# A change to a kernel

A Trainium2 kernel in Tile. Each change is traced through the code before it is run; then its result is given, and at the end why.

## The inputs

From the reference program:

~~~python
kernel_name = 'mk_conv_preact_d4_conv_nchw64_d9e0af'
~~~

The reference program's inputs, by name, type and shape:

~~~text
x: float32 [16, 64, 128, 128]
L0_conv_conv_w: float32 [64, 64]
L2_conv_W: float32 [64, 64, 3, 3]
L2_conv_b: float32 [64]
L3_conv_w_bin: float32 [64, 64, 3, 3]
L3_conv_w1x1: float32 [64, 64, 1, 1]
L3_conv_b1x1: float32 [64]
L3_conv_gamma: float32 [64]
L3_conv_beta: float32 [64]
~~~

## The kernel

This version passes the check below.

~~~python
from collections import deque
from contextlib import ExitStack
import numpy as np
import concourse.bass as bass
import concourse.tile as tile
from concourse import mybir
from concourse._compat import with_exitstack
F32 = mybir.dt.float32
AF = mybir.ActivationFunctionType
ALU = mybir.AluOpType
AX = mybir.AxisListType
B, C, H, W = 16, 64, 128, 128
P = 128
HW = H * W
HH = H // 2
NP = H // 2
R = 8
NS = HH // R
EARLY = 3
CP = 4
GN_EPS = 1e-5
BN_EPS = 1e-5
TO_SLOTS = [(0, 0, 1, 0), (0, 1, 0, 0), (0, 1, 1, 1), (1, 0, 0, 1), (1, 0, 1, 2), (1, 1, 0, 2)]
TO_PAIRS = [(0, 0, 0, 1), (0, 0, 1, 0), (0, 1, 0, 0), (1, 0, 1, 2), (1, 1, 0, 2), (1, 1, 1, 1)]
PLANE = NP * W
def single(table, n):
    for o in range(2):
        planes = [i for m, i, half, _ in table if (m, half) == (n, o)]
        if len(planes) == 1:
            return o, planes[0]
NAMES = [("I", P), ("same", P), ("hsame", P), ("gavg", P), ("gmean", P), ("bnavg", P), ("Id", C), ("q", 1),
         ("keep0", 1), ("keep1", 1), ("left", 1), ("right", 1), ("I3", 3 * P), ("lower", 1), ("upper", 1)]
AT = {}
K_END = 0
for _n, _w in NAMES:
    AT[_n] = (K_END, K_END + _w)
    K_END += _w
class InOrder:
    def __init__(self, tc, engine):
        self.tc, self.engine = tc, engine
    def __getattr__(self, name):
        call = getattr(self.engine, name)
        def ordered(*args, **kwargs):
            return self.tc.keep_in_program_order(call(*args, **kwargs))
        return ordered
def constants():
    k = np.zeros((P, K_END), np.float32)
    p = np.arange(P)
    ch = p % C
    def put(name, a):
        k[:, AT[name][0]:AT[name][1]] = a
    same = ch[:, None] == ch[None, :]
    pair = ch[:, None] // 2 == ch[None, :] // 2
    put("I", np.eye(P))
    put("same", same)
    put("hsame", 0.5 * same)
    put("gavg", 0.25 * pair)
    put("gmean", pair / (2.0 * HW))
    put("bnavg", (ch[:, None] == (p // 2)[None, :]) / (B * HW))
    put("Id", ch[:, None] == np.arange(C)[None, :])
    put("q", 0.25)
    put("keep0", (~((ch >= C // 4) & (ch < C // 2)))[:, None])
    put("keep1", (~(ch < C // 4))[:, None])
    left, right = ch < C // 4, (ch >= C // 4) & (ch < C // 2)
    put("left", left[:, None])
    put("right", right[:, None])
    put("I3", np.concatenate([np.eye(P) * m[:, None] for m in (left, ~left & ~right, right)], axis=1))
    put("lower", (p < C)[:, None])
    put("upper", (p >= C)[:, None])
    return k
@with_exitstack
def tile_kernel(ctx: ExitStack, tc: tile.TileContext, x, cw_h, w2_t, b2, wbin_t, w1_t, b1, gamma, beta, consts, out):
    nc = tc.nc
    pe, dve, act, sp, pool = (InOrder(tc, e) for e in (nc.tensor, nc.vector, nc.scalar, nc.sync, nc.gpsimd))
    PSUM = bass.MemoryType.PSUM
    cpool = ctx.enter_context(tc.tile_pool(name="cpool", bufs=1))
    dram = ctx.enter_context(tc.tile_pool(name="dram", bufs=1, space=bass.MemoryType.DRAM))
    small = ctx.enter_context(tc.tile_pool(name="small", bufs=4))
    kc = cpool.tile([P, K_END], F32, name="kc")
    def k(name):
        return kc[:, AT[name][0]:AT[name][1]]
    def const(shape, name):
        return cpool.tile(shape, F32, name=name)
    cwh = const([P, C], "cwh")
    b2_sb, b1_sb, gamma_sb, beta_sb = (const([P, 1], n) for n in ("b2_sb", "b1_sb", "gamma_sb", "beta_sb"))
    bn_sum = cpool.tile([P, B * NS], F32, name="bn_sum")
    bn_sq = cpool.tile([P, B * NS], F32, name="bn_sq")
    x2_d = [dram.tile([W + (2 * C + 1) * PLANE], F32, name=f"x2_d{b}") for b in range(B)]
    x3_d = [dram.tile([C * HW], F32, name=f"x3_d{b}") for b in range(B)]
    y_d = [dram.tile([C * HW], F32, name=f"y_d{b}") for b in range(B)]
    def flat(ap):
        return ap.rearrange("p j w -> p (j w)")
    def halves(d, h, r0, n):
        v = d[0:C * HW].rearrange("(c r) -> c r", r=HW)
        return v[:, (h * HH + r0) * W:(h * HH + r0 + n) * W]
    def pairs(d, s):
        return d.rearrange("(c j s w) -> c j s w", j=NP, s=2, w=W)[:, :, s, :]
    def planes(d, shift=0):
        return d[W + shift:W + shift + 2 * C * PLANE].rearrange("(p j w) -> p j w", j=NP, w=W)
    wpool = ctx.enter_context(tc.tile_pool(name="wpool", bufs=1))
    xin = ctx.enter_context(tc.tile_pool(name="xin", bufs=2))
    work = ctx.enter_context(tc.tile_pool(name="work", bufs=2))
    ring = ctx.enter_context(tc.tile_pool(name="ring", bufs=2))
    stp = ctx.enter_context(tc.tile_pool(name="stp", bufs=2))
    ps_two = ctx.enter_context(tc.tile_pool(name="ps_two", bufs=2, space=PSUM))
    ps_one = ctx.enter_context(tc.tile_pool(name="ps_one", bufs=1, space=PSUM))
    ps_po = ctx.enter_context(tc.tile_pool(name="ps_po", bufs=1, space=PSUM))
    ps_g = ctx.enter_context(tc.tile_pool(name="ps_g", bufs=1, space=PSUM))
    ps_sm = ctx.enter_context(tc.tile_pool(name="ps_sm", bufs=1, space=PSUM))
    def sv(name, n=1):
        return small.tile([P, n], F32, tag=name, name=name)
    def cols(o):
        return slice(o * C, (o + 1) * C)
    last = [1]
    def small_product(dst, wt, src):
        for o in (1 - last[0], last[0]):
            pe.matmul(dst[cols(o)], wt[:, cols(o)], src, start=True, stop=True)
        last[0] = o
    bank = ps_sm.tile([P, 512], F32, name="bank")
    turn = [0]
    def sm(n, rows=P):
        if n > 8:
            return bank[0:rows, P:P + n]
        turn[0] = (turn[0] + 1) % 16
        return bank[0:rows, 8 * turn[0]:8 * turn[0] + n]
    xw = wpool.tile([P, W // 2, C + 1, 2], F32, name="xw")
    pool.memset(xw[:, :, C, :], 1.0)
    wb = work.tile([P, R + 1, W + 2], F32, tag="u", name="wb")
    wb = flat(wb)[0:C, 0:9 * C].rearrange("p (y x c) -> p y x c", y=3, x=3)
    w1 = work.tile([P, R, W + 2], F32, tag="e", name="w1", bufs=1)[0:C, 0, 0:C]
    sp.dma_start(kc[:, 0:P], consts[:, 0:P])
    pool.dma_start(kc[:, P:K_END], consts[:, P:K_END])
    for t, src in ((wb, wbin_t), (w1, w1_t), (cwh, cw_h)):
        pool.dma_start(t, src)
    junk = wpool.tile([P, R * W], mybir.dt.bfloat16, name="junk")
    wbd = wpool.tile([P, P], F32, name="wbd")
    pool.memset(wbd, 0.0)
    w2 = wpool.tile([P, 3, 3, P], F32, name="w2")
    w3 = wpool.tile([P, 3, 3, P], F32, name="w3")
    pool.memset(w3, 0.0)
    xh = wpool.tile([P, 3, R + 2, W + 2], F32, name="xh")
    pool.memset(xh, 0.0)
    pool.memset(w2, 0.0)
    for t, src in ((b2_sb, b2), (b1_sb, b1), (gamma_sb, gamma), (beta_sb, beta)):
        pool.dma_start(t, src)
    for slot, i, o, ky in TO_SLOTS:
        pool.dma_start(w2[i * C:(i + 1) * C, slot, :, o * C:(o + 1) * C], w2_t[:, ky])
    w0 = wpool.tile([P, P], F32, name="w0")
    pool.memset(w0, 0.0)
    diffs, twins = {}, {}
    for name in ("d2", "d3"):
        diffs[name] = wpool.tile([P, 2, CP, W + 2], F32, name=name)
        pool.memset(diffs[name], 0.0)
        twins[name] = wpool.tile([P, 2, CP, W + 2], F32, name=f"q{name}")
        pool.memset(twins[name], 0.0)
    def weights_of_layer_3():
        for ky in range(3):
            pw = sm(3 * C, rows=C).rearrange("p (k c) -> p k c", k=3)
            for kx in range(3):
                pe.matmul(pw[:, kx, :], wb[:, ky, kx, :], w1, start=True, stop=True)
            for slot, i, o, kk in TO_PAIRS:
                if kk == ky:
                    dve.tensor_copy(w3[i * C:(i + 1) * C, slot, :, o * C:(o + 1) * C], pw)
    wm = wpool.tile([P, 3, P], F32, name="wm")
    packed = {}
    def other_weights():
        for n in range(2):
            o = 1 - single(TO_SLOTS, n)[0]
            dve.tensor_copy(wm[:, :, cols(o)], w2[:, n, :, cols(o)])
        for name, w, table in (("pk2", w2, TO_SLOTS), ("pk3", w3, TO_PAIRS)):
            dve.tensor_add(w[:, 2], w[:, 0], w[:, 1])
            packed[name] = wpool.tile([P, 2, C], F32, name=name)
            for n in range(2):
                o, i = single(table, n)
                for kx, half in ((1, i), (0, 1 - i)):
                    dve.tensor_copy(
                        packed[name][half * C:(half + 1) * C, n], w[i * C:(i + 1) * C, n, kx, o * C:(o + 1) * C]
                    )
    chains = []
    def tick():
        for c in list(chains):
            if next(c, chains) is chains:
                chains.remove(c)
    def rstd(mE, eps):
        me = sv("me", 2)
        dve.tensor_copy(me, mE)
        nv = sv("nv")
        dve.scalar_tensor_tensor(nv, me[:, 0:1], me[:, 0:1], me[:, 1:2], op0=ALU.mult, op1=ALU.subtract)
        var = sv("var")
        dve.tensor_scalar(var, nv, -1.0, eps, op0=ALU.mult, op1=ALU.add)
        sd = sv("sd")
        act.activation(sd, var, AF.Sqrt)
        yield
        r0 = sv("r0")
        dve.reciprocal(r0, sd)
        e = sv("e")
        dve.scalar_tensor_tensor(e, var, r0, r0, op0=ALU.mult, op1=ALU.mult)
        dve.tensor_scalar(e, e, -0.5, 1.5, op0=ALU.mult, op1=ALU.add)
        r = sv("r")
        dve.tensor_mul(r, r0, e)
        return r, me[:, 0:1]
    def coefficients(st, put, back=None):
        s2 = sv("s2", 2)
        dve.tensor_reduce(s2, st, axis=AX.X, op=ALU.add)
        yield
        pm = sm(2)
        small_product(pm, k("gmean"), s2)
        yield
        r, mean = yield from rstd(pm, GN_EPS)
        co = sv("co", 2) if back is None else sv("co2", 6)
        dve.tensor_copy(co[:, 0:1], r)
        dve.scalar_tensor_tensor(co[:, 1:2], mean, -1.0, r, op0=ALU.mult, op1=ALU.mult)
        if back is not None:
            dve.reciprocal(co[:, 2:3], r)
            dve.tensor_mul(co[:, 3:4], co[:, 2:3], k("left"))
            dve.tensor_mul(co[:, 4:5], co[:, 2:3], k("right"))
            dve.tensor_add(co[:, 5:6], mean, back)
        put(co)
    lead = {}
    def gram_chain(b, pg):
        gs = stp.tile([P, C + 1], F32, tag="gs", name=f"gs_{b}", bufs=1)
        dve.tensor_copy(gs, pg)
        if b > 1:
            yield
        gd = sm(C + 1)
        small_product(gd, k("same"), gs)
        yield
        g = stp.tile([P, C + 1], F32, tag="g", name=f"g_{b}", bufs=1)
        dve.tensor_scalar_mul(g, gd, 1.0 / HW)
        mu = g[:, C:C + 1]
        st = sv("st0", 2)
        dve.tensor_copy(st[:, 0:1], mu)
        junk0 = stp.tile([P, C], F32, tag="junk0", name=f"junk0_{b}", bufs=1)
        dve.scalar_tensor_tensor(
            junk0, g[:, 0:C], 1.0, k("Id"), op0=ALU.mult, op1=ALU.mult, accum_out=st[:, 1:2]
        )
        if b > 1:
            yield
        pm = sm(2)
        small_product(pm, k("gavg"), st)
        yield
        r, mean = yield from rstd(pm, GN_EPS)
        vv = sv("vv", 5)
        dve.tensor_scalar_mul(vv[:, 0:1], mu, -1.0)
        dve.tensor_sub(vv[:, 1:2], mu, mean)
        dve.tensor_copy(vv[:, 2:3], mu)
        dve.tensor_sub(vv[:, 3:4], mu, mean)
        dve.tensor_scalar_mul(vv[:, 4:5], mean, -1.0)
        if b > 1:
            yield
        pr = sm(2 * P, rows=2)
        pe.matmul(pr[:, 0:P], vv[:, 0:2], k("hsame"), start=True, stop=True)
        pe.matmul(pr[:, P:2 * P], vv[:, 2:4], k("hsame"), start=True, stop=True)
        yield
        rw = stp.tile([2, 2 * P], F32, tag="rw", name=f"rw_{b}", bufs=1)
        dve.tensor_copy(rw, pr)
        if b > 1:
            yield
        pc = sm(C)
        pe.matmul(pc, rw[:, 0:P], rw[:, P:P + C], start=True, stop=True)
        yield
        cs = stp.tile([P, 2, C], F32, tag="cs", name=f"cs_{b}", bufs=1)
        for s in range(2):
            dve.tensor_add(cs[:, s, :], pc, g[:, 0:C])
        rc = stp.tile([P, C], F32, tag="rc", name=f"rc_{b}", bufs=1)
        dve.tensor_scalar(rc, cwh, r, 0.5, op0=ALU.mult, op1=ALU.mult)
        csf = cs.rearrange("p s c -> p (s c)")
        if b > 1:
            yield
        pq = sm(C)
        small_product(pq, csf, rc)
        yield
        r2 = sv("r2")
        dve.tensor_mul(r2, r, r)
        for s in range(2):
            rows = slice(s * C, (s + 1) * C)
            dve.tensor_scalar_mul(wbd[rows, rows], pq[rows], r2[rows])
        ad = stp.tile([P, C], F32, tag="ad", name=f"ad_{b}", bufs=1)
        dve.scalar_tensor_tensor(ad, pq, r2, k("Id"), op0=ALU.mult, op1=ALU.add)
        abd = stp.tile([P, P], F32, tag="abd", name=f"abd_{b}", bufs=EARLY + 3)
        dve.tensor_add(abd, wbd, k("I"))
        if b > 1:
            yield
        pd = sm(C + 3)
        small_product(pd[:, 0:C], csf, ad)
        small_product(pd[:, C:C + 2], abd, vv[:, 2:4])
        small_product(pd[:, C + 2:C + 3], wbd, vv[:, 4:5])
        yield
        pp = stp.tile([P, 2, C], F32, tag="pp", name=f"pp_{b}", bufs=1)
        for s in range(2):
            dve.tensor_mul(pp[:, s, :], pd[:, 0:C], ad)
        av = sv("av", 3)
        dve.tensor_copy(av, pd[:, C:C + 3])
        if b > 1:
            yield
        pk = sm(1)
        small_product(pk, pp.rearrange("p s c -> p (s c)"), k("q"))
        if b > 1:
            yield
        bias = sv("bias")
        dve.tensor_copy(bias, av[:, 2:3])
        st1 = sv("st1", 2)
        dve.tensor_add(st1[:, 0:1], av[:, 0:1], bias)
        t = sv("t1")
        dve.scalar_tensor_tensor(t, av[:, 1:2], av[:, 1:2], pk, op0=ALU.mult, op1=ALU.subtract)
        dve.scalar_tensor_tensor(
            st1[:, 1:2], st1[:, 0:1], st1[:, 0:1], t, op0=ALU.mult, op1=ALU.subtract
        )
        if b > 1:
            yield
        pm = sm(2)
        small_product(pm, k("gavg"), st1)
        yield
        r, mean = yield from rstd(pm, GN_EPS)
        co = stp.tile([P, 4], F32, tag="co1", name=f"co1_{b}", bufs=EARLY + 3)
        dve.tensor_copy(co[:, 0:1], r)
        dve.tensor_sub(co[:, 1:2], bias, mean)
        dve.tensor_mul(co[:, 1:2], co[:, 1:2], r)
        dve.reciprocal(co[:, 2:3], r)
        dve.tensor_copy(co[:, 3:4], mean)
        lead[b] = abd, co
    def gram_product(pg, w):
        s = w % 2
        pe.matmul(
            pg[s * C:(s + 1) * C, :], xw[:, w // 2, 0:C, s], xw[:, w // 2, :, s],
            start=(w < 2), stop=(w >= W - 2),
        )
        last[0] = s
    def rows_to_columns(b, m, t):
        act.copy(
            xw[:, :, m * C // 8:(m + 1) * C // 8, :].rearrange("p w c t -> p c w t"),
            t.rearrange("p c (w t) -> p c w t", t=2),
        )
    def first_gram():
        pg = ps_g.tile([P, CP, W], F32, tag="g", name="pg_0")[:, 0, 0:C + 1]
        src = []
        t = sv("sd")
        dve.memset(t, 1.0)
        act.activation(t, t, AF.Sqrt)
        for m in range(NS):
            t = ring.tile([P, 2, CP, W], F32, tag="x3", name=f"x_first_{m}", bufs=NS + 2)
            t = t.rearrange("p a j w -> p (a j w)")
            for h in range(2):
                sp.dma_start(t[h * C:(h + 1) * C], halves(x[0].rearrange("c h w -> (c h w)"), h, m * R, R))
            src.append(t)
        for m in range(NS + 1):
            if m < NS:
                two = ps_two.tile([P, 2, CP, W], F32, tag="two", name=f"turned_{m}").rearrange("p a j w -> p (a j) w")
                for j in range(R):
                    pe.transpose(two[:, j], src[m][:, j * P:(j + 1) * P], k("I"))
                for h, copy in ((0, dve.tensor_copy), (1, act.copy)):
                    copy(xw[:, m * R:(m + 1) * R, 0:C, h], two[:, :, h * C:(h + 1) * C])
            if m > 0:
                for w in range(2 * R * (m - 1), 2 * R * m):
                    gram_product(pg, w)
        run(Front, 0, Front.first, 0)
        rows = []
        for m in range(NS):
            t = ring.tile([P, C // 8, W], F32, tag="x3", name=f"xr_1_{m}", bufs=NS + 2)
            sp.dma_start(t, x[1].rearrange("c h w -> h c w")[:, m * C // 8:(m + 1) * C // 8, :])
            rows.append(t)
        for link, _ in enumerate(gram_chain(0, pg)):
            if link in (2, 3, 4, 5, 6, 7):
                rows_to_columns(1, link - 2, rows[link - 2])
        for m in range(6, NS):
            rows_to_columns(1, m, rows[m])
    class Gram:
        first, last = 0, NS + 1
        def __init__(self, b):
            self.b, self.xr, self.w = b, {}, 0
        def at(self, i, q):
            b = self.b
            CG = C // 8
            if i < NS:
                if q == 0 and i != 1:
                    for m in range(i + (1 if i == 2 else 2) if i else 0, min(i + 3, NS)):
                        t = xin.tile([P, CG, W], F32, tag="xr", name=f"xr_{b}_{m}", bufs=3)
                        sp.dma_start(t, x[b].rearrange("c h w -> h c w")[:, m * CG:(m + 1) * CG, :])
                        self.xr[m] = t
                if q == 3 and i > 0:
                    for m in (0, 1) if i == 1 else (i,):
                        rows_to_columns(b, m, self.xr.pop(m))
                return
            n = 4 * (i - NS) + q
            if n == 0:
                self.pg = ps_g.tile([P, CP, W], F32, tag="g", name=f"pg_{b}")[:, 0, 0:C + 1]
            for _ in range(22 if n < 4 else 20 if n < 6 else 0):
                gram_product(self.pg, self.w)
                self.w += 1
            if n == 6:
                chains.append(gram_chain(b, self.pg))
    lo, hi = slice(0, C), slice(C, P)
    coefs2, coefs3 = {}, {}
    class Front:
        first, last = -3, NS
        def __init__(self, b):
            self.b, self.xs, self.po, self.x2 = b, {}, {}, {}
            self.st = stp.tile([P, 2, NS], F32, tag="st2", name=f"st2_{b}")
        def chunk(self, i):
            return xh[:, (self.b * NS + i) % 3]
        def normalized(self, dst, src, rows=slice(0, P)):
            act.activation(dst, src, AF.Identity, bias=self.co[rows, 1:2], scale=self.co[rows, 0:1])
        def load(self, i):
            b = self.b
            t = xin.tile([P, R, W], F32, tag="x", name=f"x_{b}_{i}")
            for h in range(2):
                sp.dma_start(flat(t[h * C:(h + 1) * C]), halves(x[b].rearrange("c h w -> (c h w)"), h, i * R, R))
            self.xs[i] = t
        def mix(self, i, g):
            if self.b == i == 0:
                if g == 0:
                    self.two = ps_two.tile([P, 2, CP, W], F32, tag="two", name="po_0_0")
                po = self.two[:, g]
            else:
                po = ps_po.tile([P, CP, W], F32, tag="po", name=f"po_{self.b}_{i}_{g}")
            small_product(po, self.abd, self.xs[i][:, g * CP:(g + 1) * CP, :])
            self.po[i, g] = po
        def prepare(self, i, g):
            po = self.po[i, g]
            self.normalized(self.chunk(i)[:, 1 + g * CP:1 + (g + 1) * CP, 1:1 + W], po)
            if g == 0 and i > 0:
                self.normalized(self.chunk(i - 1)[:, R + 1, 1:1 + W], po[:, 0, :])
            if g == 1 and i + 1 < NS:
                self.normalized(self.chunk(i + 1)[:, 0, 1:1 + W], po[:, CP - 1, :])
        def at(self, i, q):
            b = self.b
            if q == 0:
                if i == -3:
                    self.xe = xin.tile([P, W], F32, tag="xe", name=f"xe_{b}", bufs=1)
                    sp.dma_start(self.xe[lo], x[b][:, HH, :])
                    sp.dma_start(self.xe[hi], x[b][:, HH - 1, :])
                    sp.dma_start(x2_d[b][0:W].rearrange("(p w) -> p w", p=1), w0[0:1, 0:W])
                if i + 3 < NS:
                    self.load(i + 3)
                if -1 <= i < NS - 1:
                    self.prepare(i + 1, 1)
                if 1 <= i:
                    self.store(i - 1)
                    act.activation(
                        junk.rearrange("p (j w) -> p j w", w=W), self.x2.pop(i - 1), AF.Square,
                        accum_out=self.st[:, 1, i - 1:i],
                    )
                if i == NS:
                    chains.append(coefficients(self.st, lambda co: coefs2.update({b: co}), b2_sb))
            if q == 1 and -2 <= i < NS - 2:
                if i == -2:
                    self.abd, self.co = lead.pop(b)
                    self.pe = ps_g.tile([P, CP, W], F32, tag="g", name=f"pe_{b}")[:, 0, :]
                    small_product(self.pe, self.abd, self.xe)
                self.mix(i + 2, 0)
            if q == 2:
                if i == -2:
                    nc.gpsimd.memset(self.chunk(0)[lo, 0, :], 0.0)
                    self.normalized(self.chunk(0)[hi, 0, 1:1 + W], self.pe[hi], hi)
                    self.pel = small.tile([P, W], F32, tag="pel", name=f"pel_{b}", bufs=1)
                    self.normalized(self.pel[lo], self.pe[lo], lo)
                if i == NS - 2:
                    nc.gpsimd.memset(self.chunk(NS - 1)[hi, R + 1, :], 0.0)
                    act.copy(self.chunk(NS - 1)[lo, R + 1, 1:1 + W], self.pel[lo])
            if 0 <= i < NS:
                self.sobel(i, q)
            if q == 2 and -2 <= i < NS - 2:
                self.prepare(i + 2, 0)
            if q == 3 and -2 <= i < NS - 2:
                self.mix(i + 2, 1)
                self.xs.pop(i + 2)
        def sobel(self, i, q):
            b = self.b
            v = self.chunk(i)
            if q == "first of 0":
                self.u = work.tile([P, R + 1, W + 2], F32, tag="u", name=f"u_{b}_{i}")
                self.e = work.tile([P, R, W + 2], F32, tag="e", name=f"e_{b}_{i}", bufs=1)
                dve.scalar_tensor_tensor(
                    self.u, v[:, 1:R + 2, :], 3.0, v[:, 0:R + 1, :], op0=ALU.mult, op1=ALU.add
                )
                dve.tensor_sub(self.e, v[:, 2:R + 2, :], v[:, 0:R, :])
            h, p = self.u[:, 0:R, :], self.e[:, :, 0:W + 1]
            gx, gy = h[:, :, 0:W], p[:, :, 0:W]
            if q == 1:
                dve.scalar_tensor_tensor(h, h, 3.0, self.u[:, 1:R + 1, :], op0=ALU.mult, op1=ALU.add)
                dve.scalar_tensor_tensor(p, self.e[:, :, 1:W + 2], 3.0, p, op0=ALU.mult, op1=ALU.add)
                dve.tensor_sub(gx, h[:, :, 2:W + 2], gx)
                dve.scalar_tensor_tensor(gy, gy, 3.0, p[:, :, 1:W + 1], op0=ALU.mult, op1=ALU.add)
            if q == "first of 2":
                act.activation(gx, gx, AF.Abs)
                act.activation(gy, gy, AF.Abs)
            if q == 2:
                dve.scalar_tensor_tensor(
                    gx, v[:, 1:1 + R, 1:1 + W], self.co[:, 2:3], gx, op0=ALU.mult, op1=ALU.add
                )
            if q == 3:
                dve.scalar_tensor_tensor(
                    gx, gy, self.co[:, 3:4], gx, op0=ALU.add, op1=ALU.add, accum_out=self.st[:, 0, i:i + 1]
                )
                self.x2[i] = gx
        def store(self, i):
            d = planes(x2_d[self.b]).rearrange("(c s) j w -> c s j w", s=2)
            for h in range(2):
                for s in range(2):
                    j0 = (h * HH + i * R) // 2
                    sp.dma_start(
                        d[:, s, j0:j0 + R // 2, :],
                        self.x2[i][h * C:(h + 1) * C].rearrange("p (j s) w -> p s j w", s=2)[:, s],
                    )
    def by_parity(t):
        v = t[:, 0:R, :].rearrange("p (j s) w -> p s j w", s=2)
        return v[:, 0], v[:, 1]
    def difference(name, n, t, m=CP):
        even, odd = by_parity(t)
        after = t[:, 1:R + 1, :].rearrange("p (j s) w -> p s j w", s=2)[:, 1]
        dve.tensor_sub(diffs[name][:, n, 0:m, 1:1 + W], (after if n else even)[:, 0:m], odd[:, 0:m])
    def taps(o, p, wts, srcs, pad=0):
        made = []
        for kx in (1, 0, 2):
            o0, o1 = (0, W) if kx == 1 else (1, W) if kx == 0 else (0, W - 1)
            for wt, src in zip(wts, srcs):
                made.append((
                    p[cols(o), :, o0:o1], wt[:, kx, cols(o)], src[:, :, o0 + kx - 1 + pad:o1 + kx - 1 + pad]
                ))
        return made
    def issue(halves):
        n = [0, 0]
        while n[0] < len(halves[0]) or n[1] < len(halves[1]):
            o = 1 - last[0]
            if n[o] == len(halves[o]):
                o = last[0]
            dst, wt, src = halves[o][n[o]]
            n[o] += 1
            pe.matmul(dst, wt, src, start=(n[o] == 1), stop=(n[o] == len(halves[o])))
            last[0] = o
    def products(p, wts, srcs):
        issue([taps(o, p, wts, srcs) for o in range(2)])
    def shared(p, wt, t, m=CP):
        products(p[:, 0:m], [wt], [by_parity(t)[1][:, 0:m]])
    def own(p, n, table, wt, name, m=CP, both=None):
        d, q, pk = diffs[name][:, n, 0:m], twins[name][:, n, 0:m], packed[f"pk{name[1]}"][:, n]
        o, _ = single(table, n)
        some = [None, None]
        some[1 - o] = taps(1 - o, p[:, 0:m], [wt[:, n] if both is None else both], [d], 1)
        some[o] = [
            (p[cols(o), 0:m], pk, q[:, :, 1:1 + W]),
            (p[cols(o), 0:m, 0:W - 1], wt[:, n, 2, cols(o)], d[:, :, 2:1 + W]),
        ]
        issue(some)
    tiles3 = {}
    class Layer2:
        first, last = -2, NS
        def __init__(self, b):
            self.b, self.v, self.whole, self.edges, self.p = b, {}, {}, {}, {}
            self.st = stp.tile([P, 2, NS], F32, tag="st3", name=f"st3_{b}")
            tiles3[b] = []
        def load(self, i):
            b = self.b
            N = (R + 1) * W + 2
            t = ring.tile([P, N], F32, tag="v2", name=f"v2_{b}_{i}", bufs=3)
            for c0, c1, shift in ((0, C // 4, 1), (C // 4, C // 2, -1), (C // 2, C, 0)):
                cut = R * W + 1 - shift
                parts = [(0, i * R, N)] if i + 1 < NS else [(0, i * R, cut), (cut, -R, N)]
                for at, j, end in parts:
                    for s in range(2):
                        first = j * W + at - 1 + shift
                        src = x2_d[b][W + first:W + first + 2 * C * PLANE].rearrange("(c s n) -> s c n", s=2, n=PLANE)
                        sp.dma_start(t[s * C + c0:s * C + c1, at:end], src[s, c0:c1, 0:end - at])
            self.v[i] = t[:, 1:N - 1].rearrange("p (j w) -> p j w", w=W)
            self.whole[i] = t
        def store(self, i):
            d, t = x3_d[self.b], tiles3[self.b][i]
            for s in range(2):
                v = pairs(d, 1)[:, i * R:(i + 1) * R, :].rearrange("c (n s) w -> c s n w", s=2)
                sp.dma_start(v[:, s], t[hi, s])
            for s in range(2):
                j = i * R + 1 + s
                m = CP if i + 1 < NS or s == 0 else CP - 1
                if j + 2 * m <= NP:
                    v = pairs(d, 0)[:, j:j + 2 * m, :].rearrange("c (n s) w -> c s n w", s=2)[:, 0]
                else:
                    v = pairs(d, 0)[:, j - 1:j - 1 + 2 * m, :].rearrange("c (n s) w -> c s n w", s=2)[:, 1]
                sp.dma_start(v, t[lo, s, 0:m])
            if i + 1 == NS:
                sp.dma_start(pairs(d, 0)[:, 0:1, :], t[lo, 1, CP - 1:CP])
        def twin(self, n):
            d, q = diffs["d2"], twins["d2"]
            _, i = single(TO_SLOTS, n)
            pool.dma_start(flat(q[cols(i), n]), flat(d[cols(i), n]))
            pool.dma_start(
                flat(q[cols(1 - i), n])[:, 1:CP * (W + 2)], flat(d[cols(i), n])[:, 0:CP * (W + 2) - 1]
            )
        def square(self, i):
            act.activation(
                junk, tiles3[self.b][i].rearrange("p s j w -> p (s j w)"), AF.Square,
                accum_out=self.st[:, 1, i:i + 1],
            )
        def at(self, i, q):
            b = self.b
            closing = i + 1 == NS
            m = CP - 1 if closing else CP
            if q == 0:
                if 1 <= i:
                    two = self.p.pop(i - 1)[0]
                    e = self.edges.pop(i - 1).rearrange("p t (m n) -> p t n m", n=2)
                    for side, w in ((0, 0), (1, W - 1)):
                        dve.tensor_add(two[:, :, :, w], two[:, :, :, w], e[:, side])
                    x3 = ring.tile([P, 2, CP, W], F32, tag="x3", name=f"x3_{b}_{i - 1}", bufs=NS + 2)
                    tiles3[b].append(x3)
                    dve.scalar_tensor_tensor(
                        x3.rearrange("p s j w -> p s (j w)"), two.rearrange("p s j w -> p s (j w)"), 1.0,
                        self.c.unsqueeze(1).to_broadcast([P, 2, CP * W]),
                        op0=ALU.mult, op1=ALU.add, accum_out=self.st[:, 0, i - 1:i],
                    )
                if 0 <= i < NS:
                    difference("d2", 0, self.v[i], m)
                    self.twin(0)
            if q == 1:
                if i == 0:
                    self.wi = stp.tile([P, 2, 3, P], F32, tag="wi", name=f"wi_{b}", bufs=1)
                    for n, base in ((0, w2[:, 2]), (1, wm)):
                        dve.scalar_tensor_tensor(
                            self.wi[:, n].rearrange("p k o -> p (k o)"), k("I3"), self.co[:, 2:3],
                            base.rearrange("p k o -> p (k o)"), op0=ALU.mult, op1=ALU.add,
                        )
                if -1 <= i < NS - 1:
                    if i == -1:
                        self.co = coefs2.pop(b)
                    t, f = self.v[i + 1], self.whole.pop(i + 1)
                    act.activation(f, f, AF.Identity, bias=self.co[:, 1:2], scale=self.co[:, 0:1])
                    e = stp.tile([P, 2, R], F32, tag="edges", name=f"edges_{b}_{i + 1}", bufs=3)
                    for side, at in ((0, 0), (1, W + 1)):
                        for rows, j in ((lo, 1), (hi, 0)):
                            n = at + j * W
                            pool.tensor_scalar_mul(
                                e[rows, side], f[rows, n:n + (R - 1) * W + 1:W], self.co[rows, 3 + side:4 + side]
                            )
                    self.edges[i + 1] = e
                    pool.tensor_scalar_mul(t[:, :, 0], t[:, :, 0], k("keep0"))
                    pool.tensor_scalar_mul(t[:, :, W - 1], t[:, :, W - 1], k("keep1"))
                if i + 2 < NS:
                    self.load(i + 2)
                if i == NS:
                    self.square(i - 1)
                    chains.append(coefficients(self.st, lambda co: coefs3.update({b: co})))
            if q == 2:
                if 0 <= i < NS:
                    t = self.v[i]
                    one = ps_one.tile([P, CP, W], F32, tag="one", name=f"one2_{b}_{i}")
                    two = ps_two.tile([P, 2, CP, W], F32, tag="two", name=f"two2_{b}_{i}")
                    self.p[i] = two, one
                    shared(one, self.wi[:, 0], t, m)
                    if closing:
                        small_product(one[:, m, :], w0, t[:, R, :])
                    both = self.wi[:, 1]
                    own(two[:, 1], 1, TO_SLOTS, w2, "d2", m, both)
                    if closing:
                        p = two[:, 1, m:CP]
                        issue([taps(0, p, [both], [t[:, R:R + 1, :]]), taps(1, p, [both], [t[:, R - 1:R, :]])])
                if 1 <= i < NS:
                    self.square(i - 1)
                if 1 <= i:
                    self.store(i - 1)
            if q == 3:
                if 0 <= i < NS:
                    t = self.v.pop(i)
                    two, one = self.p[i]
                    both = self.wi[:, 1]
                    own(two[:, 0], 0, TO_SLOTS, w2, "d2", m, both)
                    if closing:
                        p, srcs = two[:, 0, m:CP], [t[:, R - 2:R - 1, :], t[:, R - 1:R, :]]
                        issue([taps(0, p, [w2[:, 0], both], srcs), taps(1, p, [both, w2[:, 1]], srcs)])
            if q == "first of 3" and 0 <= i < NS:
                self.c = ring.tile([P, CP * W], F32, tag="c2", name=f"c2_{b}_{i}", bufs=1)
                act.activation(self.c, flat(self.p[i][1]), AF.Identity, bias=self.co[:, 5:6])
            if q == "last of 3" and -1 <= i < NS - 1:
                difference("d2", 1, self.v[i + 1], CP if i + 2 < NS else CP - 1)
                self.twin(1)
    class Layer3:
        first, last = -1, NS
        def __init__(self, b):
            self.b, self.v, self.p, self.y = b, {}, {}, {}
        def prepare(self, i):
            b, tiles = self.b, tiles3[self.b]
            t = ring.tile([P, R + 1, W], F32, tag="v3", name=f"v3_{b}_{i}")
            self.v[i] = t
            def norm(dst, src, co):
                act.activation(dst, src, AF.Identity, bias=co[:, 1:2], scale=co[:, 0:1])
            if i == 0:
                self.co = coefs3.pop(b)
                self.edge = {}
                for half in ("lower", "upper"):
                    self.edge[half] = sv(f"edge_{half}", 2)
                    dve.tensor_scalar_mul(self.edge[half], self.co, k(half))
                norm(t[:, 0, :], tiles[NS - 1][:, 1, CP - 1, :], self.edge["lower"])
            else:
                norm(t[:, 0, :], tiles[i - 1][:, 1, CP - 1, :], self.co)
            v = t[:, 1:R + 1, :].rearrange("p (n s) w -> p s n w", s=2)
            norm(v[:, 0], tiles[i][:, 0], self.co)
            m = CP if i + 1 < NS else CP - 1
            norm(v[:, 1, 0:m], tiles[i][:, 1, 0:m], self.co)
            if m < CP:
                norm(t[:, R, :], tiles[i][:, 1, m, :], self.edge["upper"])
        def twin(self, n):
            d, q = diffs["d3"], twins["d3"]
            _, i = single(TO_PAIRS, n)
            act.copy(q[cols(i), n, :, 1:1 + W], d[cols(i), n, :, 1:1 + W])
            act.copy(q[cols(1 - i), n, :, 2:2 + W], d[cols(i), n, :, 1:1 + W])
        def at(self, i, q):
            b = self.b
            n = b * NS + i
            if q == 0 and 0 <= i < NS:
                self.twin(1)
                t = self.v[i]
                one = ps_one.tile([P, CP, W], F32, tag="one", name=f"one3_{b}_{i}")
                two = ps_two.tile([P, 2, CP, W], F32, tag="two", name=f"two3_{b}_{i}")
                self.p[i] = two, one
                shared(one, w3[:, 2], t)
                own(two[:, 0], 0, TO_PAIRS, w3, "d3")
            if q == 1:
                if 0 <= i < NS:
                    two, one = self.p[i]
                    own(two[:, 1], 1, TO_PAIRS, w3, "d3")
                    self.v.pop(i)
                    self.c = ring.tile([P, CP * W], F32, tag="c3", name=f"c3_{b}_{i}", bufs=1)
                    act.activation(self.c, flat(one), AF.Identity, bias=b1_sb)
                if i + 1 < NS:
                    self.prepare(i + 1)
                if 1 <= i:
                    y = self.y.pop(i - 1)
                    for s in range(2):
                        for z in range(2):
                            v = pairs(y_d[b], s)[:, (i - 1) * R:i * R, :].rearrange("c (n z) w -> c z n w", z=2)
                            sp.dma_start(v[:, z], y[s * C:(s + 1) * C, z])
            if q == 2:
                if 0 <= i < NS:
                    y = ring.tile([P, 2, CP, W], F32, tag="y", name=f"y_{b}_{i}")
                    self.y[i] = y
                    two = self.p.pop(i)[0].rearrange("p s j w -> p s (j w)")
                    dve.scalar_tensor_tensor(
                        y.rearrange("p s j w -> p s (j w)"), two, 1.0,
                        self.c.unsqueeze(1).to_broadcast([P, 2, CP * W]),
                        op0=ALU.mult, op1=ALU.add, accum_out=bn_sum[:, n:n + 1],
                    )
                if i + 1 < NS:
                    difference("d3", 0, self.v[i + 1])
            if q == 3:
                if i + 1 < NS:
                    self.twin(0)
                    difference("d3", 1, self.v[i + 1])
                if 0 <= i < NS:
                    act.activation(
                        junk, self.y[i].rearrange("p s j w -> p (s j w)"), AF.Square,
                        accum_out=bn_sq[:, n:n + 1],
                    )
    starts = ((Layer3, 35), (Layer2, 25), (Front, 15))
    live = {}
    def run(stage, b, i, q):
        if 0 <= b < B and stage.first <= i <= stage.last:
            if (stage, b) not in live:
                live[stage, b] = stage(b)
            live[stage, b].at(i, q)
    first_gram()
    pace = {}
    at = 12
    for b in range(1, B):
        pace[b] = at, 2 if b <= 2 * EARLY else 1
        at += NS // pace[b][1] + (2 if b == 2 * EARLY else 0)
    last_one = NS * (B - 1) + starts[0][1]
    steps = last_one + NS + 1
    N = R * W
    parts = [(b, q) for b in range(B) for q in range(C * HW // P // N)]
    room, loaded = deque(), deque()
    def whole(d, q):
        return d.rearrange("(p n) -> p n", p=P)[:, q * N:(q + 1) * N]
    def rest(pool, tag, shape, bufs, n=None):
        for m in range(bufs if n is None else n):
            t = pool.tile([P] + shape, F32, tag=tag, name=f"end_{tag}_{len(room)}", bufs=bufs)
            while len(t.shape) > 2:
                t = t.rearrange("p a b c -> p (a b) c" if len(t.shape) == 4 else "p a b -> p (a b)")
            room.append(t[:, 0:N])
    def slices(t, n):
        room.extend(t[:, j * N:(j + 1) * N] for j in range(n))
    fetched = [0]
    def fetch():
        n = fetched[0]
        if n < len(parts):
            b, q = parts[n]
            yt, rt = room.popleft(), room.popleft()
            sp.dma_start(yt, whole(y_d[b], q))
            sp.dma_start(rt, whole(x3_d[b], q))
            loaded.append((yt, rt))
            fetched[0] += 1
    for step in range(starts[2][1] - 2, steps):
        for q in range(4):
            for b in range(B):
                i = step - starts[2][1] - NS * b
                if 0 <= i < NS and q in (0, 2):
                    live[Front, b].sobel(i, f"first of {q}")
                if q == 3:
                    run(Layer2, b, step - starts[1][1] - NS * b, "first of 3")
            for stage, at in starts:
                for b in range(B):
                    run(stage, b, step - at - NS * b, q)
            if q == 3:
                for b in range(B):
                    run(Layer2, b, step - starts[1][1] - NS * b, "last of 3")
            for b in range(1, B):
                at, n = pace[b]
                for m in range(n):
                    v = 4 * n * (step - at) + n * q + m
                    if b > 1 or v >= 4 * NS:
                        run(Gram, b, v // 4, v % 4)
            if step == starts[2][1] - 1 and q == 1:
                weights_of_layer_3()
                other_weights()
            tick()
            if step == last_one and q == 0:
                slices(xw.rearrange("p w c t -> p (w c t)"), 8)
                slices(xh.rearrange("p a j w -> p (a j w)"), 3)
                rest(xin, "x", [R, W], 2)
                rest(xin, "xr", [C // 8, W], 3)
                rest(work, "u", [R + 1, W + 2], 2)
                rest(work, "e", [R, W + 2], 1)
                rest(ring, "v2", [(R + 1) * W + 2], 3)
                for t in (diffs["d2"], twins["d2"]):
                    slices(t.rearrange("p n j w -> p (n j w)"), 1)
            if step >= last_one and q == 2:
                n = 3 if step == last_one else 1 if step < last_one + NS - 2 else 0
                rest(ring, "x3", [2, CP, W], NS + 2, n)
            if step >= last_one and len(room) > 1:
                fetch()
    while chains:
        tick()
    rest(ring, "x3", [2, CP, W], NS + 2, NS + 2 - 3 - (NS - 3))
    rest(ring, "y", [2, CP, W], 2)
    rest(ring, "v3", [R + 1, W], 2)
    while len(room) > 1:
        fetch()
    mv = cpool.tile([P, 2], F32, name="mv")
    dve.tensor_reduce(mv[:, 0:1], bn_sum, axis=AX.X, op=ALU.add)
    dve.tensor_reduce(mv[:, 1:2], bn_sq, axis=AX.X, op=ALU.add)
    pm = sm(2)
    pe.matmul(pm, k("bnavg"), mv, start=True, stop=True)
    me = cpool.tile([P, 2], F32, name="me_bn")
    dve.tensor_copy(me, pm)
    var = cpool.tile([P, 1], F32, name="var_bn")
    dve.scalar_tensor_tensor(var, me[:, 0:1], me[:, 0:1], me[:, 1:2], op0=ALU.mult, op1=ALU.subtract)
    dve.tensor_scalar(var, var, -1.0, BN_EPS, op0=ALU.mult, op1=ALU.add)
    sd = cpool.tile([P, 1], F32, name="sd_bn")
    act.activation(sd, var, AF.Sqrt)
    r0 = cpool.tile([P, 1], F32, name="r0_bn")
    dve.reciprocal(r0, sd)
    e = cpool.tile([P, 1], F32, name="e_bn")
    dve.scalar_tensor_tensor(e, var, r0, r0, op0=ALU.mult, op1=ALU.mult)
    dve.tensor_scalar(e, e, -0.5, 1.5, op0=ALU.mult, op1=ALU.add)
    sc = cpool.tile([P, 1], F32, name="sc")
    dve.tensor_mul(sc, r0, e)
    dve.tensor_mul(sc, sc, gamma_sb)
    sh = cpool.tile([P, 1], F32, name="sh")
    dve.tensor_mul(sh, me[:, 0:1], sc)
    dve.tensor_sub(sh, beta_sb, sh)
    for b, q in parts:
        yt, rt = loaded.popleft()
        act.activation(yt, yt, AF.Relu, bias=sh, scale=sc)
        dve.scalar_tensor_tensor(rt, yt, 255.0, rt, op0=ALU.min, op1=ALU.add)
        sp.dma_start(whole(out[b].rearrange("c h w -> (c h w)"), q), rt)
        room.extend((yt, rt))
        if len(room) > 8:
            fetch()
def kernel(x, L0_conv_conv_w, L2_conv_W, L2_conv_b, L3_conv_w_bin, L3_conv_w1x1, L3_conv_b1x1, L3_conv_gamma,
           L3_conv_beta):
    import concourse.bacc as bacc
    from concourse.bass_utils import run_bass_kernel_spmd
    def laid(a):
        return np.ascontiguousarray(a)
    def both(a):
        return laid(np.tile(np.asarray(a).reshape(C, -1), (2, 1)))
    def twice(a):
        return laid(np.repeat(np.asarray(a).reshape(C, -1), 2, axis=0))
    given = {
        "x": laid(x),
        "cw_h": both(np.asarray(L0_conv_conv_w).T),
        "w2_t": laid(np.asarray(L2_conv_W).transpose(1, 2, 3, 0)),
        "b2": both(L2_conv_b),
        "wbin_t": laid(np.asarray(L3_conv_w_bin).transpose(0, 2, 3, 1)),
        "w1_t": laid(np.asarray(L3_conv_w1x1).reshape(C, C).T),
        "b1": both(L3_conv_b1x1),
        "gamma": twice(L3_conv_gamma),
        "beta": twice(L3_conv_beta),
        "consts": constants(),
    }
    nc = bacc.Bacc("TRN2", target_bir_lowering=False, num_devices=1)
    args = {
        n: nc.dram_tensor(f"in_{n}", a.shape, mybir.dt.from_np(a.dtype), kind="ExternalInput").ap()
        for n, a in given.items()
    }
    out = nc.dram_tensor("out_0", (B, C, H, W), F32, kind="ExternalOutput").ap()
    with tile.TileContext(nc) as tc:
        tile_kernel(tc, **args, out=out)
    res = run_bass_kernel_spmd(nc, [{f"in_{n}": a for n, a in given.items()}], core_ids=[0])
    return res.results[0]["out_0"]
~~~

## The check

Each version is built for the chip and then run in the instruction-level simulator with its race detector on. The run must end, and the outputs must be finite and agree with the reference within bounds. A version can fail by a data race, a semaphore race, a deadlock, NaN or inf, wrong values, a read of memory that it has not written, or a refusal by the build. The simulator fills memory that was never written with NaN and refuses most reads of bytes that still belong to an earlier tile. Tile gives a tile its slot at its first write; tiles of one tag take their slots in the order in which the code first writes them, while other ready work may be reordered; a deadlock over slots is found when the kernel is built. The race detector takes semaphore waits and drains, with what follows from them, as order. Queue order serves between TensorE's matmuls and transposes, except in the row-tile case below; on another engine it does not order a compute instruction's write after an earlier compute instruction's read, whatever the distance. It also counts as data races, when nothing orders them, two engines on one PSUM bank and 32-partition quadrant, reads included; two matmuls from different row tiles of one tiling mode into one bank and quadrant; and two Pool instructions in which different Q7 cores both read or both write the same 16 partitions, the cores being counted from each operand's start partition. A wait on an engine's compute instruction covers its earlier compute instructions. Most reads of SBUF or PSUM bytes last written under another tensor's name are refused, padding included.

## Change 1, to the kernel above

~~~diff
--- before.py
+++ after.py
@@ -125,9 +125,9 @@
         return bank[0:rows, 8 * turn[0]:8 * turn[0] + n]
     xw = wpool.tile([P, W // 2, C + 1, 2], F32, name="xw")
     pool.memset(xw[:, :, C, :], 1.0)
-    wb = work.tile([P, R + 1, W + 2], F32, tag="u", name="wb")
-    wb = flat(wb)[0:C, 0:9 * C].rearrange("p (y x c) -> p y x c", y=3, x=3)
-    w1 = work.tile([P, R, W + 2], F32, tag="e", name="w1", bufs=1)[0:C, 0, 0:C]
+    wb = ring.tile([P, (R + 1) * W + 2], F32, tag="v2", name="wb", bufs=3)
+    wb = wb[0:C, 0:9 * C].rearrange("p (y x c) -> p y x c", y=3, x=3)
+    w1 = ring.tile([P, R + 1, W], F32, tag="v3", name="w1")[0:C, 0, 0:C]
     sp.dma_start(kc[:, 0:P], consts[:, 0:P])
     pool.dma_start(kc[:, P:K_END], consts[:, P:K_END])
     for t, src in ((wb, wbin_t), (w1, w1_t), (cwh, cw_h)):
@@ -160,20 +160,20 @@
                 pe.matmul(pw[:, kx, :], wb[:, ky, kx, :], w1, start=True, stop=True)
             for slot, i, o, kk in TO_PAIRS:
                 if kk == ky:
-                    dve.tensor_copy(w3[i * C:(i + 1) * C, slot, :, o * C:(o + 1) * C], pw)
+                    act.copy(w3[i * C:(i + 1) * C, slot, :, o * C:(o + 1) * C], pw)
     wm = wpool.tile([P, 3, P], F32, name="wm")
     packed = {}
     def other_weights():
         for n in range(2):
             o = 1 - single(TO_SLOTS, n)[0]
-            dve.tensor_copy(wm[:, :, cols(o)], w2[:, n, :, cols(o)])
+            pool.tensor_copy(wm[:, :, cols(o)], w2[:, n, :, cols(o)])
         for name, w, table in (("pk2", w2, TO_SLOTS), ("pk3", w3, TO_PAIRS)):
             dve.tensor_add(w[:, 2], w[:, 0], w[:, 1])
             packed[name] = wpool.tile([P, 2, C], F32, name=name)
             for n in range(2):
                 o, i = single(table, n)
                 for kx, half in ((1, i), (0, 1 - i)):
-                    dve.tensor_copy(
+                    pool.tensor_copy(
                         packed[name][half * C:(half + 1) * C, n], w[i * C:(i + 1) * C, n, kx, o * C:(o + 1) * C]
                     )
     chains = []
@@ -331,6 +331,7 @@
             xw[:, :, m * C // 8:(m + 1) * C // 8, :].rearrange("p w c t -> p c w t"),
             t.rearrange("p c (w t) -> p c w t", t=2),
         )
+    rows = []
     def first_gram():
         pg = ps_g.tile([P, CP, W], F32, tag="g", name="pg_0")[:, 0, 0:C + 1]
         src = []
@@ -354,16 +355,14 @@
                 for w in range(2 * R * (m - 1), 2 * R * m):
                     gram_product(pg, w)
         run(Front, 0, Front.first, 0)
-        rows = []
+        live[Front, 0].load(1)
         for m in range(NS):
             t = ring.tile([P, C // 8, W], F32, tag="x3", name=f"xr_1_{m}", bufs=NS + 2)
             sp.dma_start(t, x[1].rearrange("c h w -> h c w")[:, m * C // 8:(m + 1) * C // 8, :])
             rows.append(t)
         for link, _ in enumerate(gram_chain(0, pg)):
-            if link in (2, 3, 4, 5, 6, 7):
+            if link in (2, 3, 4, 5, 6):
                 rows_to_columns(1, link - 2, rows[link - 2])
-        for m in range(6, NS):
-            rows_to_columns(1, m, rows[m])
     class Gram:
         first, last = 0, NS + 1
         def __init__(self, b):
@@ -407,10 +406,8 @@
                 sp.dma_start(flat(t[h * C:(h + 1) * C]), halves(x[b].rearrange("c h w -> (c h w)"), h, i * R, R))
             self.xs[i] = t
         def mix(self, i, g):
-            if self.b == i == 0:
-                if g == 0:
-                    self.two = ps_two.tile([P, 2, CP, W], F32, tag="two", name="po_0_0")
-                po = self.two[:, g]
+            if self.b == 0 and (i, g) in ((0, 1), (1, 0)):
+                po = ps_two.tile([P, 2, CP, W], F32, tag="two", name=f"po_0_{i}_{g}")[:, 0]
             else:
                 po = ps_po.tile([P, CP, W], F32, tag="po", name=f"po_{self.b}_{i}_{g}")
             small_product(po, self.abd, self.xs[i][:, g * CP:(g + 1) * CP, :])
@@ -430,7 +427,7 @@
                     sp.dma_start(self.xe[lo], x[b][:, HH, :])
                     sp.dma_start(self.xe[hi], x[b][:, HH - 1, :])
                     sp.dma_start(x2_d[b][0:W].rearrange("(p w) -> p w", p=1), w0[0:1, 0:W])
-                if i + 3 < NS:
+                if i + 3 < NS and i + 3 not in self.xs:
                     self.load(i + 3)
                 if -1 <= i < NS - 1:
                     self.prepare(i + 1, 1)
@@ -806,24 +803,27 @@
                     v = 4 * n * (step - at) + n * q + m
                     if b > 1 or v >= 4 * NS:
                         run(Gram, b, v // 4, v % 4)
-            if step == starts[2][1] - 1 and q == 1:
+            if step == starts[2][1] and q < 3:
+                rows_to_columns(1, NS - 3 + q, rows[NS - 3 + q])
+            if step == starts[2][1] + 1 and q == 1:
                 weights_of_layer_3()
                 other_weights()
             tick()
-            if step == last_one and q == 0:
+            if step == last_one - NS and q == 0:
                 slices(xw.rearrange("p w c t -> p (w c t)"), 8)
                 slices(xh.rearrange("p a j w -> p (a j w)"), 3)
                 rest(xin, "x", [R, W], 2)
                 rest(xin, "xr", [C // 8, W], 3)
                 rest(work, "u", [R + 1, W + 2], 2)
                 rest(work, "e", [R, W + 2], 1)
+            if step == last_one and q == 0:
                 rest(ring, "v2", [(R + 1) * W + 2], 3)
                 for t in (diffs["d2"], twins["d2"]):
                     slices(t.rearrange("p n j w -> p (n j w)"), 1)
             if step >= last_one and q == 2:
                 n = 3 if step == last_one else 1 if step < last_one + NS - 2 else 0
                 rest(ring, "x3", [2, CP, W], NS + 2, n)
-            if step >= last_one and len(room) > 1:
+            if step >= last_one - NS and q == 3 and len(room) > 1:
                 fetch()
     while chains:
         tick()
~~~

### Trace

1. Hunks in order.
   - `wb` moves from `work` tag "u" to `ring` tag "v2" (bufs=3), and `w1` from "e" to `ring` tag "v3" (bufs 2).
   - The `w3` copies go from DVE to `act.copy`.
   - The `wm` copies and the `packed` copies go from DVE to Pool.
   - `rows` becomes outer. `load(1)` of Front 0 moves early, and `rows_to_columns` for m=5,6,7 leaves `first_gram`.
   - `mix` puts (0,1) and (1,0) of b=0 in `ps_two` and (0,0) in `ps_po`.
   - The load gets the guard `i + 3 not in self.xs`.
   - The late turns run at step 15, q 0..2. The layer-3 weights run at step 16, q 1.
   - The room is opened at `last_one - NS`, and fetches run only at q 3.

2. Tags of `wb` and `w1`. `wb` needs 9*64 = 576 of 9*128+2 = 1154 elements, and `w1` takes `[0:C, 0, 0:C]` of a [P,9,128] tile. Their last readers are the matmuls at step 16. The first real v2 tile comes from `Layer2.load(0)` at i=-2, step 23, and the first v3 tile from `prepare(0)` at step 34. Could "u" or "e" still be wanted by the weights when sobel starts at step 15? No, since both were moved away. No slot cycle arises.

3. Bank use of the delayed weights. `pw` is `bank[0:64, 128:320]`. Is a chain holding that region at step 16, q 1? `gram_chain(0)` was exhausted by `enumerate`. `gram_chain(1)` is appended when v-32 = 6, at q 3 of step 16. Front's coefficients come at step 23. The region is free. ACT reads PSUM legally, and Tile orders the matmul, the copies and the next matmul on that bank. `w3` is read by the DVE add in program order afterwards, then by layer 3 at step 35.

4. Late turns. Links 2..6 give rows 0..4, and step 15 gives `NS - 3 + q` = 5, 6, 7. The products of b=1 begin at v=32, that is step 16, q 0, after all eight turns. Gram 2 first writes `xw` at v=7, step 16, q 3, m=1, while b=1's products end at v=37, q 2. The x3 tag has 10 slots: 8 `src` tiles and 8 rows; the `src` tiles are read by the transposes before the later rows need slots. Layer 2's x3 tiles come after step 25. This closes.

5. Front's early load. `run(Front, 0, -3, 0)` loads chunk 0 and `load(1)` takes the second slot of "x". At i=-2 the guard skips. At i=-1 `load(2)` needs chunk 0's slot, whose last readers are `mix(0,0)` and `mix(0,1)` at i=-2. For other b, `self.xs` lacks the key, so nothing changes.

6. `mix` in PSUM. Banks: two 2x2, one 1, po 1, g 1, sm 1 = 8, unchanged. Order for b=0: po(0,0) in `ps_po`, (0,1) in a "two" tile at q 3 of i=-2, (1,0) in another at q 1 of i=-1, then po(1,1). Each is written in full by `small_product` over both column halves before `prepare` reads it. The next "two" tile is Layer 2's at step 27 or so. Clean.

7. The tail. `last_one` = 155, so room opens at 147. The last Gram starts at step 102 and ends near 111. Front 15 starts at 135 and stores its last chunk at 143. So `xw`, `xh`, x, xr, u and e are finished. Room is 8+3+2+3+2+1 = 19, which gives eight fetches over 147..154 (16 buffers), leaving 3. At 155 five more arrive, then three x3. The fetches read `y_d[0]`, `y_d[1]` and so on, written long before. x3 spare tiles are first written later than before, after Layer 3's `prepare(1)` has freed tile 0. No cycle. `d2` and `v2` keep step 155.

8. Duplicate `end_x3_n` names: now 8,9,10, then 9 at step 156. By the same count the passing code gives `end_x3_1` at both 158 and 160, so a repeat name builds.

9. The Pool copies. Operands are SBUF fp32, legal for Pool. Writers: `w2` by Pool memset and DMAs, waited for by the copies that read their bytes. `w3` is written by ACT before the pk3 copies.

10. Are the Pool copies ordered among themselves across Q7 cores? `single(TO_SLOTS, 0)` gives o=0, i=1; n=1 gives o=1, i=0. The sequence on Pool is:
    - `wm[:, :, cols(1)]` from `w2[:, 0]`, start partition 0, 128 partitions: core 4 reads and writes 64-79.
    - `wm[:, :, cols(0)]` from `w2[:, 1]`, same cores.
    - pk2, n=0, kx=1, half=1: out `packed[64:128]`, in `w2[64:128]`. Counted from start 64, core 0 reads and writes partitions 64-79.
    - pk2, n=0, kx=0, half=0: in starts at 64, out at 0.

    So core 4 in the `wm` copy and core 0 in the pk2 copy both read, and both write, partitions 64-79.

11. Does a wait separate them? The pk2 copy reads columns `cols(0)` of `w2[:, 0]`, which only the memset and DMAs wrote. The DVE add between writes only `w[:, 2]`, which pk2 does not read. `packed["pk2"]` is a fresh `wpool` tile. The bytes are disjoint from `wm`, so no data dependency creates a wait. Program order remains, and the Trainium skill (GPSIMD Engine Reference) states that consecutive Pool instructions are not a barrier between Q7 cores.

12. Does older Pool code have the same shape without order? In `Layer2.at`, `e[hi]` copies start at 64 and are followed by a full-width write `t[:, :, 0]`. There `f` at 129+128j is read and `t[:, :, 0]` writes 1+128j, the same bytes. That is a true write-after-read, so a wait exists. The `wm`/pk2 pair has no such shared byte.

13. Weighing. Slots, banks, tail and late turns hold. The one open access is the pair of Pool copies, full width then start 64, with nothing between them to wait on. The check names precisely that pattern as a data race; it stays uncertain only if the detector also demands shared bytes. The forecast is a data race on Pool.

Verdict before the run: it fails with a data race (chance of passing: 35 in 100).

### Result

The version passed the check. It also gave the right result on a Trainium2 chip.

## Why change 1 passed

A near version deadlocked:

~~~text
DeadlockException: Deadlock detected!
Tile e_0_0_589 (needed by I-591, InstTensorTensor from kernel.py::44) is waiting for a slot of tag 'e' of pool 'work' (bufs=1); all of that tag's slots are held by w1_153.
Tile po_0_2_1_613 (needed by I-614, InstMatmult from kernel.py::44) is waiting for a slot of tag 'po' of pool 'ps_po' (bufs=1); all of that tag's slots are held by po_0_2_0_598.
Tile x_0_4_620 (needed by I-621, InstDMACopy from kernel.py::44) is waiting for a slot of tag 'x' of pool 'xin' (bufs=2); all of that tag's slots are held by x_0_2_575, x_0_3_592.
If the tiles on a line above must be live at the same time, raise bufs= for their tag or give some of them another tag.
[cut]
~~~

From that version to this one:

~~~diff
--- before.py
+++ after.py
@@ -126,7 +126,7 @@
     xw = wpool.tile([P, W // 2, C + 1, 2], F32, name="xw")
     pool.memset(xw[:, :, C, :], 1.0)
-    wb = work.tile([P, R + 1, W + 2], F32, tag="u", name="wb")
-    wb = flat(wb)[0:C, 0:9 * C].rearrange("p (y x c) -> p y x c", y=3, x=3)
-    w1 = work.tile([P, R, W + 2], F32, tag="e", name="w1", bufs=1)[0:C, 0, 0:C]
+    wb = ring.tile([P, (R + 1) * W + 2], F32, tag="v2", name="wb", bufs=3)
+    wb = wb[0:C, 0:9 * C].rearrange("p (y x c) -> p y x c", y=3, x=3)
+    w1 = ring.tile([P, R + 1, W], F32, tag="v3", name="w1")[0:C, 0, 0:C]
     sp.dma_start(kc[:, 0:P], consts[:, 0:P])
     pool.dma_start(kc[:, P:K_END], consts[:, P:K_END])
~~~

The change computes the layer-3 weights at step 16, q 1, but sobel of chunk 0 starts at step 15. In the near version `w1` sat in `work` tag "e" (`bufs=1`). The message says `e_0_0_589` waits for the slot held by `w1_153`.

The rest of the cycle follows from the code. Without `e`, the sobel results and the ACT `Abs` calls behind them do not come. `prepare(2, 0)` is later on ACT, so `po_0_2_0_598` keeps the only "po" slot. `po_0_2_1_613` cannot be written, and the matmuls reading `w1` are behind it on the in-order PE stream. The held x tiles in the message follow.

`w1 = ring.tile([P, R + 1, W], F32, tag="v3", name="w1")` breaks the cycle, because the first real v3 tile comes at step 34. `wb` goes to "v2", first needed at step 23. Before the change the weights were made at step 14, ahead of sobel, which protected the old tags.

The Pool copies pass too. The `wm` and pk2 copies write different tensors and read different parts of `w2`, so no byte is shared with a write. That alone does not explain the pass, because the check counts cores and partitions, not bytes. Whether a wait lies between the copies, or the detector asks for more, is not shown by any message. The chip run was also right.

The trace in hindsight. The forecast of step 13 went wrong. Step 10 counted the cores correctly, core 4 against core 0 on partitions 64-79. Step 11 found "The bytes are disjoint from `wm`", so the stale read that the GPSIMD page warns of, a Pool instruction reading what a different core wrote in the preceding one, does not arise here. From the lack of a data dependency it concluded that only program order remains, which was not shown in the built program. Step 13 made that the forecast of a race, and the run reported none.

Step 12 looked only at `e[hi]`. The unchanged kernel also has `t[:, :, W - 1]` written full width at step 29, q 1, followed at q 2 by the memset of `self.chunk(NS - 1)[hi, R + 1, :]`, start 64, on other bytes; no shared byte links them, and that kernel passes. This memset is issued through `nc.gpsimd` and not through the in-order wrapper, so its place in the built Pool stream is not certain.

Step 6 dates Layer 2's first "two" tile to step 27 "or so"; it is step 25, q 2. That changes nothing. Step 2 did reach the risk that the near version shows, but gave it two lines and did not follow the PE and ACT order behind it.

To carry over. When work that reads a borrowed slot is moved later, compare its new step with the first write of the tag's next tile, and follow in-order PE and ACT work between them. When copies move to Pool, count the cores from each operand's start partition and look for a wait between copies whose cores differ on the same partitions; where the printed code does not settle whether there is one, leave the forecast open.
